# A change to a kernel

A Trainium2 kernel in Tile. Each change is traced through the code before it is run; then its result is given, and at the end why.

## The inputs

From the reference program:

~~~python
kernel_name = 'mk_seq_postln_d1_jaxref_r4_eff9ad'
_drawn_inputs = setup_inputs
def setup_inputs(seed: int=0):
    np.random.seed(seed)
    _w = jnp.asarray
    def _L0_attn_setup():
        import jax, jax.numpy as jnp
        import numpy as np
        import math
        def _alibi_slopes(n_heads):
            def pow2(n):
                start = 2 ** (-2 ** (-(math.log2(n) - 3)))
                return [start ** i for i in range(n)]
            if math.log2(n_heads).is_integer():
                slopes = pow2(n_heads)
            else:
                closest = 2 ** math.floor(math.log2(n_heads))
                slopes = pow2(closest) + _alibi_slopes(2 * closest).tolist()[0::2][:n_heads - closest]
            return np.asarray(slopes, dtype=np.float32)
        key = jax.random.key(seed)
        ks = jax.random.split(key, 4)
        B, L, D = (2, 512, 256)
        s = 1.0 / math.sqrt(D)
        return {'x': jax.random.normal(ks[0], (B, L, D), jnp.float32), 'Wqkv': jax.random.normal(ks[1], (D, 3 * D), jnp.float32) * s, 'bqkv': jnp.zeros((3 * D,), jnp.float32), 'Wout': jax.random.normal(ks[2], (D, D), jnp.float32) * s, 'bout': jnp.zeros((D,), jnp.float32)}
    _L0_attn_in = _L0_attn_setup()
    def _L0_ffn_setup():
        import math
        import jax, jax.numpy as jnp
        import numpy as np
        NUM_EXPERTS = 8
        TOP_K = 2
        CAPACITY_FACTOR = 1.0
        B, S, H, I = (4, 512, 256, 1024)
        key = jax.random.key(seed)
        k_x, k_rw, k_wi, k_wo = jax.random.split(key, 4)
        x = jax.random.normal(k_x, (B, S, H), dtype=jnp.float32)
        lim = math.sqrt(6.0 / (H + NUM_EXPERTS))
        router_w = jax.random.uniform(k_rw, (NUM_EXPERTS, H), minval=-lim, maxval=lim, dtype=jnp.float32)
        router_b = jnp.zeros((NUM_EXPERTS,), dtype=jnp.float32)
        experts_inter = jax.random.normal(k_wi, (NUM_EXPERTS - 1, H, I), dtype=jnp.float32) / math.sqrt(H)
        experts_out = jax.random.normal(k_wo, (NUM_EXPERTS - 1, I, H), dtype=jnp.float32) / math.sqrt(I)
        return {'x': x, 'router_w': router_w, 'router_b': router_b, 'experts_inter': experts_inter, 'experts_out': experts_out}
    _L0_ffn_in = _L0_ffn_setup()
    _d = {'L0_attn_x': _L0_attn_in['x'], 'L0_attn_Wqkv': _L0_attn_in['Wqkv'], 'L0_attn_bqkv': _L0_attn_in['bqkv'], 'L0_attn_Wout': _L0_attn_in['Wout'], 'L0_attn_bout': _L0_attn_in['bout'], 'L0_ffn_router_w': _L0_ffn_in['router_w'], 'L0_ffn_router_b': _L0_ffn_in['router_b'], 'L0_ffn_experts_inter': _L0_ffn_in['experts_inter'], 'L0_ffn_experts_out': _L0_ffn_in['experts_out']}
    _x0 = _d['L0_attn_x']
    _d['L0_attn_x'] = jax.random.normal(jax.random.fold_in(jax.random.key(seed), 1), (2, 2048, 256), dtype=_x0.dtype)
    del _x0
    return _d
def setup_inputs(seed=0):
    import zlib
    import numpy as np
    out = dict(_drawn_inputs(seed))
    spreads = {'L0_attn_bqkv': (0.0, 0.1), 'L0_attn_bout': (0.0, 0.1), 'L0_ffn_router_b': (0.0, 0.1)}
    factors = {}
    for name, (base, spread) in spreads.items():
        noise = np.random.default_rng([zlib.crc32(name.encode()), seed]).standard_normal(out[name].shape)
        drawn = base * np.exp(spread * noise) if base else spread * noise
        out[name] = jnp.asarray(drawn.astype(out[name].dtype))
    for name, factor in factors.items():
        out[name] = (out[name] * factor).astype(out[name].dtype)
    return out
~~~

## The kernel

This version passes the check below. Parts that the changes do not touch are left out, as marked.

~~~python
import math
from contextlib import ExitStack
import numpy as np
import concourse.bass as bass
import concourse.tile as tile
from concourse import mybir
from concourse._compat import with_exitstack
from concourse.bass_types import dram_disjoint_views
F32 = mybir.dt.float32
F32R = mybir.dt.float32r
I32 = mybir.dt.int32
U32 = mybir.dt.uint32
AF = mybir.ActivationFunctionType
ALU = mybir.AluOpType
AX = mybir.AxisListType
P = 128
B, L, D = 2, 2048, 256
H, HD = 16, 16
G = 4
HG = H // G
NT = B * L // P
TB = L // P
QB = 512
NQB = L // QB
NE, CAP, FF = 7, 512, 1024
NX = NE + 1
NSLOT = NE * CAP
NTOK = B * L
ROW = D + NE + 1
EPS = 1e-5
SMALL_SCORE, SMALL_V, ZERO_EXP, SHIFT = 16.0, 1e6, 88.0, 40.0
NE_COLS, E_ZERO = 960, 416
def alibi_slopes():
    start = 2 ** (-(2 ** (-(math.log2(H) - 3))))
    return np.asarray([start**i for i in range(H)], dtype=np.float32)
def shape_constants():
# ... lines 37 to 42 left out
        inside, before, behind = (pos >= lo) & (pos < hi), pos < lo, pos >= hi
# ... lines 44 to 69 left out
    small = np.concatenate(
        [
# ... lines 72 to 76 left out
            np.tile(NX - np.arange(NX), (P, 1)),
            np.tile(CAP * np.arange(NX), (P, 1)),
            np.tile(np.arange(NX) < NE, (P, 1)),
            (NSLOT + p)[:, None],
            np.tile(P * np.arange(8), (P, 1)),
# ... lines 82 to 85 left out
    return {
        "c_q": np.tile(q1, (HG, 1)),
        "c_k": np.tile(k1, (HG, 1)),
# ... lines 89 to 97 left out
):
    nc = tc.nc
    slopes = alibi_slopes()
    const = ctx.enter_context(tc.tile_pool(name="const", bufs=1))
    small = ctx.enter_context(tc.tile_pool(name="small", bufs=2))
    ps_st = ctx.enter_context(tc.tile_pool(name="ps_st", bufs=3, space=bass.MemoryType.PSUM))
    ps_acc = ctx.enter_context(tc.tile_pool(name="ps_acc", bufs=2, space=bass.MemoryType.PSUM))
    dram = ctx.enter_context(tc.tile_pool(name="dram", bufs=1, space=bass.MemoryType.DRAM))
    xbuf = dram.tile([NSLOT + 8 * P, ROW], F32, name="xbuf")
    xbuf_by = dram_disjoint_views(xbuf[:, :], 8)
    abuf = dram.tile([NTOK, D], F32, name="abuf")
    abuf_by = dram_disjoint_views(abuf[:, :], CAP // P)
    qd = [[[dram.tile([8, 2, HD, QB], F32, name=f"qd_{b}_{m}_{i}") for i in range(NQB)] for m in range(2)] for b in range(B)]
    kd = [[[dram.tile([8, 2, HD, 2, QB], F32, name=f"kd_{b}_{m}_{i}") for i in range(NQB)] for m in range(2)] for b in range(B)]
    vd = [[dram.tile([P, 4, D], F32, name=f"vd_{b}_{i}") for i in range(NQB)] for b in range(B)]
    def st_tile(name):
        return ps_st.tile([P, 2, QB], F32, tag="st", name=name)
    wqk_sb = const.tile([P, 2, 2, D], F32, name="wqk_sb")
    wv_sb = const.tile([P, 2, D], F32, name="wv_sb")
    wo_sb = const.tile([P, 2, D], F32, name="wo_sb")
    first_sb = const.tile([P, first.shape[1]], F32, name="first_sb")
    cs = const.tile([P, c_small.shape[1]], F32, name="cs")
    x_all = const.tile([P, NT, ROW], F32, name="x_all")
    p_rt = ctx.enter_context(tc.tile_pool(name="p_rt", bufs=2))
    p_xr = ctx.enter_context(tc.tile_pool(name="p_xr", bufs=1))
    pctx = ExitStack()
    p_x = pctx.enter_context(tc.tile_pool(name="p_x", bufs=2, side="right"))
    p_s = pctx.enter_context(tc.tile_pool(name="p_s", bufs=2, side="right"))
    p_s1 = pctx.enter_context(tc.tile_pool(name="p_s1", bufs=1, side="right"))
    actx = ExitStack()
    p_k = actx.enter_context(tc.tile_pool(name="p_k", bufs=3))
    p_q = actx.enter_context(tc.tile_pool(name="p_q", bufs=2))
    p_v = actx.enter_context(tc.tile_pool(name="p_v", bufs=2))
    p_e = actx.enter_context(tc.tile_pool(name="p_e", bufs=1))
    p_pr = actx.enter_context(tc.tile_pool(name="p_pr", bufs=6))
    p_t = actx.enter_context(tc.tile_pool(name="p_t", bufs=1))
    p_pair = actx.enter_context(tc.tile_pool(name="p_pair", bufs=4))
    def load_x(b, i):
        xb = p_x.tile([P, 2, QB], F32, tag="xb", name=f"xb_{b}_{i}")
        nc.sync.dma_start(out=xb, in_=xt[b].rearrange("(c p) l -> p c l", p=P)[:, :, i * QB : (i + 1) * QB])
        return xb
    w0_sb = p_xr.tile([P, 4 * ROW], F32, tag="xr", name="w0_sb")[:, 0 : 8 * P].rearrange(
# ... lines 140 to 151 left out
    fk_sb = const.tile([P, 2, 12, H], F32, name="fk_sb")
    bo_sb = const.tile([P, D], F32, name="bo_sb")
    rb_sb = const.tile([P, NX], F32, name="rb_sb")
    rw_sb = const.tile([P, 2, NX], F32, name="rw_sb")
# ... lines 156 to 158 left out
    def load_rest():
        nc.sync.dma_start(out=bo_sb, in_=bout.partition_broadcast(P))
        nc.sync.dma_start(out=wo_sb, in_=wo.rearrange("p (m e) -> p m e", m=2))
        nc.sync.dma_start(out=fk_sb, in_=c_fk)
        nc.sync.dma_start(out=cs, in_=c_small)
        nc.sync.dma_start(out=rb_sb, in_=rb.partition_broadcast(P))
        nc.sync.dma_start(out=rw_sb, in_=rw.rearrange("(c p) e -> p c e", p=P))
    def load_residual(i):
        xs = x_all[:, 4 * i : 4 * i + 4, 0:D]
        nc.sync.dma_start(out=xs, in_=xv[:, 4 * i : 4 * i + 4, :])
        nc.gpsimd.tensor_tensor(xs, xs, bo_sb.unsqueeze(1).to_broadcast([P, 4, D]), ALU.add)
        nc.gpsimd.tensor_copy(x_all[:, 4 * i : 4 * i + 4, D + NE].bitcast(U32), token[:, 4 * i : 4 * i + 4])
    def clear_slots():
        for e in range(NE):
            nc.sync.dma_start(out=xbuf[e * CAP : (e + 1) * CAP, :].rearrange("(s p) d -> p s d", p=P), in_=fill[0])
        nc.sync.dma_start(
            out=abuf[NTOK - QB : NTOK, :].rearrange("(s p) d -> p s d", p=P), in_=fill[0][:, :, 0:D]
        )
    def whole_bias():
        yield 0
        rows = p_pr.tile([P, 2, QB], F32, tag="pr", name="bv_rows")[:, :, 0:P]
        nc.vector.tensor_copy(rows, bv_sb.unsqueeze(2).to_broadcast([P, 2, P]))
        ps = st_tile("bo")
        for m in range(2):
            nc.tensor.matmul(ps[:, 0, 0:D], rows[:, m, :], wo_sb[:, m, :], start=(m == 0), stop=(m == 1))
        nc.vector.tensor_tensor(bo_sb, ps[:, 0, 0:D], bo_sb, ALU.add)
    def make_fill():
        fill.append(p_xr.tile([P, 4, ROW], F32, tag="xr", name="fill"))
        nc.gpsimd.memset(fill[0], 0.0)
        nc.gpsimd.tensor_copy(fill[0][:, :, D + NE].bitcast(U32), token[:, NT - 4 : NT])
    at = 0
    def part(n):
        nonlocal at
        at += n
        return cs[:, at - n : at]
    ident, ones, before = part(P), part(P), part(P)
# ... lines 195 to 198 left out
    keep_w = const.tile([P, NT], F32, name="keep_w")
    base = const.tile([P, 5, NX], F32, name="base")
    bad = const.tile([1, 2], F32, name="bad")
    n2 = const.tile([P, B, 2, 2, NQB], F32, name="n2")
    vm = const.tile([P, B, NQB, 2], F32, name="vm")
    def rstd(var, n, name):
        nv = small.tile([P, n], F32, tag=f"nv{n}", name=f"nv_{name}")
        s0 = small.tile([P, n], F32, tag=f"s0{n}", name=f"s0_{name}")
        r0 = small.tile([P, n], F32, tag=f"r0{n}", name=f"r0_{name}")
        nc.vector.tensor_scalar(nv, var, EPS, -0.5, ALU.add, ALU.mult)
        nc.vector.tensor_scalar(s0.bitcast(I32), nv.bitcast(I32), 1, None, ALU.arith_shift_right)
        nc.vector.tensor_scalar(
            r0.bitcast(I32), s0.bitcast(I32), -1.0, float(0x5F3759DF - 2**22 - 2**30), ALU.mult, ALU.add
        )
        for _ in range(3):
            if n == 1:
                nc.vector.scalar_tensor_tensor(s0, r0, nv, r0, ALU.mult, ALU.mult)
            else:
                nc.vector.tensor_mul(s0, r0, r0)
                nc.vector.tensor_mul(s0, s0, nv)
            nc.vector.scalar_tensor_tensor(r0, s0, 1.5, r0, ALU.add, ALU.mult)
        return r0
    def project_qk(b, m, i, xb, queue=nc.sync):
        n0 = f"{b}_{m}_{i}"
        hi = p_s.tile([P, 2, QB], F32R, tag="hi", name=f"hi_{n0}")
        lo = p_s.tile([P, 2, QB], F32R, tag="lo", name=f"lo_{n0}")
# ... lines 225 to 240 left out
        sq = p_s1.tile([P, 2, QB], F32, tag="sq", name=f"sq_{n0}")
# ... lines 242 to 244 left out
        ps = st_tile(f"nrm_{n0}")
# ... lines 246 to 257 left out
    def project_v(b, i, xb, keep=None, queue=nc.sync):
        vs = p_s.tile([P, 4, D], F32, tag="vs", name=f"vs_{b}_{i}")
# ... lines 260 to 281 left out
        queue.dma_start(out=vd[b][i], in_=vs)
        if keep is not None:
            keep(vs)
    def project_all(b):
        xb = load_x(b, 0)
        for i in range(NQB):
            xb_next = load_x(b, i + 1) if i + 1 < NQB else None
            yield 1
            for m in range(2):
                yield from project_qk(b, m, i, xb)
                yield 2
            yield from project_v(b, i, xb)
            yield 2
            xb = xb_next
    def find_flag():
        mx = small.tile([P, 2, B, 2], F32, tag="mx", name="mx")
        top = small.tile([P, 1], F32, tag="mxt", name="mxt")
        for a in range(2):
            nc.vector.tensor_reduce(mx[:, a, :, :], n2[:, :, :, a, :], AX.X, ALU.max)
        nc.vector.tensor_reduce(top, vm.rearrange("p b i h -> p (b i h)"), AX.X, ALU.max)
        yield 4
        ps = st_tile("flag_s")
        for a in range(2):
            nc.tensor.transpose(ps[0:4, a, 0:P], mx[:, a, :, :].rearrange("p b m -> p (b m)"), ident)
        nc.tensor.transpose(ps[0:1, 0, P : 2 * P], top, ident)
        by_head = small.tile([4, 2, 32], F32, tag="mxh", name="mxh")
        nc.vector.tensor_reduce(by_head, ps[0:4, :, 0:P].rearrange("p a (c h) -> p a h c", c=4), AX.X, ALU.max)
        nc.vector.tensor_tensor(by_head[:, 0, :], by_head[:, 0, :], by_head[:, 1, :], ALU.mult)
        high = small.tile([4, 1], F32, tag="mx4", name="mx4")
        nc.vector.tensor_reduce(high, by_head[:, 0, :], AX.X, ALU.max)
        nc.vector.tensor_scalar(high, high, 0.99 / (4 * SMALL_SCORE) ** 2 / 0.98, None, ALU.mult)
        two = small.tile([1, 2], F32, tag="two", name="two")
        nc.vector.tensor_reduce(two[:, 0:1], ps[0:1, 0, P : 2 * P], AX.X, ALU.max)
        nc.vector.tensor_scalar(two[:, 0:1], two[:, 0:1], 1.0 / SMALL_V**2, None, ALU.mult)
        yield 4
        ps = st_tile("flag_t")
        nc.tensor.transpose(ps[0:1, 0, 0:4], high, ident[0:4, 0:4])
        nc.vector.tensor_reduce(two[:, 1:2], ps[0:1, 0, 0:4], AX.X, ALU.max)
        one = small.tile([1, 1], F32, tag="one", name="one")
        nc.vector.tensor_reduce(one, two, AX.X, ALU.max)
        nc.vector.tensor_scalar(bad[:, 0:1], one, 1.0, None, ALU.is_gt)
    def reach(g, hp):
        return int((2 * SMALL_SCORE + ZERO_EXP) / slopes[4 * g + 2 * hp + 1]) + 1
# ... lines 325 to 345 left out
        after = []
# ... lines 347 to 353 left out
    def bins(found):
        made, fill = [[]], 0
        for kind, t, q0, q1 in found:
            if fill and (fill == QB or q1 - q0 == QB and kind != "E"):
                made.append([])
                fill = 0
            while q0 < q1:
                if fill == QB:
                    made.append([])
# ... lines 363 to 368 left out
    def mixed(others, own, n_behind):
        cut = len(others) - n_behind
        steps = others[:cut]
        for i in range(n_behind):
            steps += [own[i], others[cut + i]]
        return steps + own[n_behind:]
    def aligned(n, packed, kinds):
        one, two = packed
        spare = (len(two) - len(one)) // 2
        kind = "A" if n < NQB // 2 else "B"
        if kinds == "E":
            return [
# ... lines 381 to 385 left out
        if not spare:
            return mixed([[(0, b0, False), (1, b1, False)] for b0, b1 in zip(one, two)], own, 3)
        whole = [i for i, b_ in enumerate(two) if len(b_) == 1 and b_[0][0] == kind and b_[0][3] - b_[0][2] == QB]
        twice = whole[1 : 1 + 2 * spare]
        at_ = whole[0] + 1
# ... lines 391 to 394 left out
        ]
        return mixed(steps, own, 3 if n == 2 else 2)
    step = 0
    keys_in, queries_in, values_in = [0], [0], []
    waiting = []
    def later(gen, wait=0):
        waiting.append([step + wait, gen])
    def pump():
        for w in waiting:
            if w[0] <= step:
                try:
                    wait = next(w[1])
                except StopIteration:
                    waiting.remove(w)
                    return
                if wait is not None:
                    w[0] = step + wait
                    return
    def finish(gen):
        for w in [w for w in waiting if w[1] is gen]:
            waiting.remove(w)
        for _ in gen:
            pass
    def project_out(b, m, n, at_t):
        ps = st_tile(f"o_{b}_{m}_{n}").rearrange("p a (u e) -> p (a u) e", e=D)
        for u in range(4):
            nc.tensor.matmul(ps[:, u, :], at_t[:, u * P : (u + 1) * P], wo_sb[:, m, :], start=True, stop=True)
        xs = x_all[:, b * TB + 4 * n : b * TB + 4 * n + 4, 0:D]
        nc.vector.tensor_tensor(xs, ps, xs, ALU.add)
        if m == 1:
            yield from route(b, n)
        yield 0
    def unit_tiles(b, g):
        ks = [p_k.tile([P, L], F32R, tag="k", name=f"k_{b}_{g}_{hp}") for hp in range(2)]
        return ks, p_v.tile([P, TB, HG * HD], F32, tag="vu", name=f"vu_{b}_{g}")
    def load_keys(b, g, i, ks, queue=nc.sync):
        for hp in range(2):
            h0 = 4 * (g % 2) + 2 * hp
            last["k"] = queue.dma_start(
                out=ks[hp][:, i * QB : (i + 1) * QB].bitcast(F32),
                in_=kd[b][g // 2][i][h0 : h0 + 2].rearrange("h i d r c -> (h i d r) c"),
            )
    def load_values(b, g, i, vu):
        nc.sync.dma_start(
            out=vu[:, 4 * i : 4 * i + 4, :], in_=vd[b][i][:, :, g * HG * HD : (g + 1) * HG * HD]
        )
    def load_unit(b, g):
        ks, vu = unit_tiles(b, g)
        with tc.issue_after(last["q"].ins):
            for i in range(NQB):
                load_keys(b, g, i, ks)
            for i in range(NQB):
                load_values(b, g, i, vu)
        return ks, vu
    def load_tables(b, g, queue=nc.sync):
        e = p_e.tile([P, HG, NE_COLS], F32, tag="e", name=f"e_{b}_{g}")
        for j in range(0, HG, 2 if queue is nc.scalar else HG):
            hs = slice(j, j + (2 if queue is nc.scalar else HG))
            last["e"] = queue.dma_start(out=e[:, hs, :], in_=c_e[HG * g : HG * g + HG][hs].rearrange("h p x -> p h x"))
        f = None
        if g:
            f = p_e.tile([P, 2, QB], F32, tag="f", name=f"f_{b}_{g}")
            with tc.issue_after(last["q"].ins):
                nc.sync.dma_start(out=f, in_=c_fq[g])
        return e, f
    def load_q(b, g, n, queue=nc.sync):
        q = p_q.tile([P, 2, QB], F32R, tag="q", name=f"q_{b}_{g}_{n}")
        for hp in range(2):
            h0 = 4 * (g % 2) + 2 * hp
            rows = qd[b][g // 2][n][h0 : h0 + 2].rearrange("h r d c -> (h r d) c")
            last["q"] = queue.dma_start(
                out=q[:, hp, :].bitcast(F32), in_=rows.unsqueeze(1).to_broadcast([64, 2, QB])
            )
        return q
    def values(b, g, n, vu):
        va = p_v.tile([P, TB, HG, 32], F32, tag="va", name=f"va_{b}_{g}_{n}")
        v4 = vu.rearrange("p t (j d) -> p t j d", j=HG)
        if g == 0:
            nc.gpsimd.tensor_copy(va[:, :, :, 0:HD], v4)
            nc.gpsimd.memset(va[:, :, :, HD:32], 1.0)
            return va
        parts = []
        if n:
            parts.append((0, 4 * n, fk_sb[:, 0, 12 - 4 * n : 12, HG * g : HG * g + HG]))
        if n < NQB - 1:
            parts.append((4 * n + 4, TB, fk_sb[:, 1, 0 : 12 - 4 * n, HG * g : HG * g + HG]))
        for t0, t1, f in parts:
            fb = f.unsqueeze(3).to_broadcast([P, t1 - t0, HG, HD])
            nc.gpsimd.tensor_tensor(va[:, t0:t1, :, 0:HD], v4[:, t0:t1], fb, ALU.mult)
            nc.gpsimd.tensor_copy(va[:, t0:t1, :, HD:32], fb)
        d = slice(4 * n, 4 * n + 4)
        nc.gpsimd.tensor_copy(va[:, d, :, 0:HD], v4[:, d])
        nc.gpsimd.memset(va[:, d, :, HD:32], 1.0)
        return va
    pairs = {}
    pending = []
    def add_values(s):
        blk_, made = s
        n_most = max(len(b_) for _, b_, _, _ in made)
        for idx in range(n_most):
            for hp, bin_, pr, extra in made:
                if idx >= len(bin_):
                    continue
                kind, t, q0, q1, c0 = bin_[idx]
                while blk_["va"] is va_first and t // 4 not in values_in:
                    pump()
                for jj in range(2):
                    j = 2 * hp + jj
                    to, row = ("X", jj) if extra else (kind, j)
                    key = (to, j)
                    blk_["left"][key] -= q1 - q0
# ... lines 506 to 516 left out
    def block(b, g, n, ks, va, e_t, f_t, q_t):
        n0 = f"{b}_{g}_{n}"
# ... lines 519 to 523 left out
        for hp, bin_, extra in (s_ for s__ in steps for s_ in s__):
            for kind, _, q0, q1, _ in bin_:
                for jj in range(2):
                    key = ("X" if extra else kind, 2 * hp + jj)
                    left[key] = left.get(key, 0) + q1 - q0
        accs, sums, also = {}, [], []
        def acc(kind):
            if kind not in accs:
                accs[kind] = ps_acc.tile([P, QB], F32, tag="acc", name=f"acc_{n0}_{kind}")
            return accs[kind]
        def done(kind):
            a = accs.pop(kind)
            if kind == "X":
                f = f_t["BA".index("A" if n < NQB // 2 else "B")]
                w = p_t.tile([P, QB // 32, 32], F32, tag="turned", name=f"wX_{n0}").rearrange("p b r -> p (b r)")
                nc.vector.tensor_tensor(w[64:P, :], a[0:64, :], f[64:P, :], ALU.mult)
                also.append(w)
                return
            if kind in "BA":
                w = p_t.tile([P, QB], F32, tag=f"w{kind}", name=f"w{kind}_{n0}")
                nc.vector.tensor_tensor(w, a, f_t["BA".index(kind)], ALU.mult)
                if also and kind == ("A" if n < NQB // 2 else "B"):
                    nc.vector.tensor_tensor(w[64:P, :], w[64:P, :], also.pop()[64:P, :], ALU.add)
                sums.append(w)
# ... lines 548 to 554 left out
            turned = p_t.tile([P, QB // 32, 32], F32, tag="turned", name=f"turned_{n0}")
            nc.vector.transpose(turned.rearrange("p b r -> p (b r)"), r)
            rec = small.tile([P, QB // 32], F32, tag="rec", name=f"rec_{n0}")
            nc.vector.reciprocal(rec, turned[:, :, HD])
            half = g % 2
            if not half:
                pairs[b, n] = p_pair.tile([P, QB // 32, 2, HD], F32, tag="pair", name=f"pair_{n0}")
# ... lines 562 to 567 left out
            if half:
                at_t = p_t.tile([P, QB], F32, tag="at", name=f"at_{n0}")
# ... lines 570 to 573 left out
        for i, bins_ in enumerate(steps):
            made = []
            for hp, bin_, extra in bins_:
                ps = st_tile(f"s_{n0}_{i}_{hp}")
                w = bin_[-1][4] + bin_[-1][3] - bin_[-1][2]
                for kind, t, q0, q1, c0 in bin_:
                    while b == 0 and g == 0 and t // 4 not in keys_in:
                        pump()
                    for jj in range(2):
# ... lines 583 to 590 left out
                pr = p_pr.tile([P, 2, QB], F32, tag="pr", name=f"pr_{n0}_{i}_{hp}")
                nc.scalar.activation(pr[:, :, 0:w], ps[:, :, 0:w], AF.Exp, scale=1.0 / math.sqrt(HD))
                for kind, t, q0, q1, c0 in bin_:
                    if kind in "DE":
# ... lines 595 to 604 left out
    def route(b, n):
        last = (b, n) == (B - 1, NQB - 1)
        rests = (5, 2, 2, 5) if (b, n) == (B - 1, NQB - 2) else (7, 3, 3, 9)
        while len(routed) < NQB * b + n - 1:
            yield None
        t0 = b * TB + 4 * n
        n0 = f"{b}_{n}"
        mv = p_rt.tile([P, 4, 2], F32, tag="mv", name=f"mv_{n0}")
        for u in range(4):
            st6 = small.tile([P, 6], F32, tag="st6", name=f"st6_{n0}_{u}")
            nc.vector.bn_stats(st6, x_all[:, t0 + u, 0:D])
            nc.vector.bn_aggr(mv[:, u, :], st6)
        rs = rstd(mv[:, :, 1], 4, f"ln1_{n0}")
        for u in range(4):
            xs = x_all[:, t0 + u, 0:D]
            nc.vector.tensor_scalar(xs, xs, mv[:, u, 0:1], rs[:, u : u + 1], ALU.subtract, ALU.mult)
        yield rests[0]
        ps = st_tile(f"rt_{n0}")
        for u in range(4):
            for c in range(2):
                nc.tensor.transpose(
                    ps[:, c, u * P : (u + 1) * P], x_all[:, t0 + u, c * P : (c + 1) * P], ident
                )
        xr = p_xr.tile([P, 4, ROW], F32, tag="xr", name=f"xr_{n0}").rearrange("p u d -> p (u d)")[:, 0 : 2 * QB].rearrange("p (c l) -> p c l", c=2)
        nc.vector.tensor_copy(xr, ps)
        yield rests[1]
        pl = st_tile(f"lg_{n0}")
        for u in range(4):
            for c in range(2):
                nc.tensor.matmul(
                    pl[:, 0, u * NX : (u + 1) * NX],
                    xr[:, c, u * P : (u + 1) * P],
                    rw_sb[:, c, :],
                    start=(c == 0),
# ... lines 639 to 641 left out
        def wide(name):
            return p_rt.tile(full, F32, tag=name, name=f"{name}_{n0}")
        def thin(name):
            return p_rt.tile([P, 4], F32, tag=name, name=f"{name}_{n0}")
        def over_e(a):
            return a.unsqueeze(2).to_broadcast(full)
        def over_t(a):
            return a.unsqueeze(1).to_broadcast(full)
# ... lines 650 to 654 left out
        nc.vector.tensor_reduce(top, lg, AX.X, ALU.max)
        nc.vector.tensor_tensor(lg, lg, over_e(top), ALU.subtract)
        yield rests[2]
        nc.scalar.activation(lg, lg, AF.Exp)
        nc.vector.tensor_reduce(tot, lg, AX.X, ALU.add)
# ... lines 660 to 679 left out
        nc.vector.tensor_tensor(tmp, lg, mask, ALU.mult)
        nc.vector.tensor_scalar(keep_w[:, t0 : t0 + 4], tmp[:, :, NE], 1.0, None, ALU.add)
        if last:
            return
        nc.vector.tensor_copy(x_all[:, t0 : t0 + 4, D : D + NE], tmp[:, :, 0:NE])
        kept = p_xr.tile([P, 4, ROW], F32, tag="xr", name=f"kept_{n0}")[:, :, 0:D]
        nc.gpsimd.tensor_tensor(
            kept, x_all[:, t0 : t0 + 4, 0:D], keep_w[:, t0 : t0 + 4].unsqueeze(2).to_broadcast([P, 4, D]), ALU.mult
        )
        nc.sync.dma_start(out=abuf[t0 * P : t0 * P + QB, :].rearrange("(s p) d -> p s d", p=P), in_=kept)
        yield rests[3]
        while len(routed) < NQB * b + n:
            yield None
        ps = st_tile(f"cnt_{n0}")
# ... lines 694 to 710 left out
        slot_i = p_rt.tile([P, 2, 4], U32, tag="slot", name=f"slot_{n0}")
# ... lines 712 to 726 left out
        if (b, n) == (B - 1, NQB - 2):
            one = small.tile([1, 1], F32, tag="one", name="fill")
# ... lines 729 to 733 left out
    NC = FF // P
    def load_expert(e):
        w1_sb = p_w.tile([P, 2, FF], F32, tag="w1", name=f"w1_{e}")
        w2_sb = p_w.tile([P, NC, D], F32, tag="w2", name=f"w2_{e}")
        nc.sync.dma_start(out=w1_sb, in_=w1[e].rearrange("(c p) f -> p c f", p=P))
        nc.sync.dma_start(out=w2_sb, in_=w2[e].rearrange("(c p) d -> p c d", p=P))
        return w1_sb, w2_sb
    mctx = ExitStack()
    mctx.enter_context(tc.manual_schedule(engines={mybir.EngineType.PE, mybir.EngineType.Activation}))
# ... lines 743 to 745 left out
    va_first = p_v.tile([P, TB, HG, 32], F32, tag="va", name="va_0_0_0")
    nc.gpsimd.memset(va_first[:, :, :, HD:32], 1.0)
    def early(hp):
        ps = st_tile(f"qk0_{hp}")
# ... lines 750 to 752 left out
        for a in range(2):
            both = p_pr.tile([P, 2, QB], F32, tag="pr", name=f"both_{hp}_{a}")
# ... lines 755 to 766 left out
    def first_values(i):
        def keep(vs):
            nc.gpsimd.tensor_copy(
                va_first[:, 4 * i : 4 * i + 4, :, 0:HD],
                vs[:, :, 0 : HG * HD].rearrange("p t (j d) -> p t j d", j=HG),
            )
        for _ in project_v(0, i, xbs[i], keep):
            pass
        values_in.append(i)
    def next_x():
        if len(xbs) < 2 * NQB:
            xbs.append(load_x(0, len(xbs) % NQB))
# ... lines 779 to 792 left out
        for _ in range(2):
# ... lines 794 to 825 left out
    still = p_pr.tile([P, 2, QB], F32, tag="pr", name="still")
# ... lines 827 to 829 left out
    tiny = small.tile([1, 1], F32, tag="one", name="tiny")
    nc.scalar.activation(tiny, still[0:1, 0, 0:1], AF.Exp)
    q_first = p_q.tile([P, 2, QB], F32R, tag="q", name="q_0_0_0")
    first_tables = load_tables(0, 0, nc.scalar)
    for hp in range(2):
        early(hp)
# ... lines 836 to 841 left out
    make_fill()
    loaded = (ks, vu), first_tables, q_first
    second = project_all(1)
    for u, (b, g, blocks) in enumerate(units):
        (ks, vu), (e_t, f_t), q_t = loaded
        fs = None if f_t is None else (f_t[:, 0, :], f_t[:, 1, :])
        va = va_first if u == 0 else None
        for n in blocks:
            if u in (1, 2):
                with tc.issue_after(last["q"].ins):
                    load_residual(NQB * (u - 1) + n)
            if u == 1 and n == 2:
                with tc.issue_after(last["q"].ins):
                    clear_slots()
            if g or va is None:
                va = values(b, g, n, vu)
            if u == 0 and n + 1 in blocks:
                q_next = None
            elif n + 1 in blocks:
                q_next = load_q(b, g, n + 1)
            elif u + 1 < len(units):
                nb, ng, nblocks = units[u + 1]
                if (nb, ng) == (0, 2):
                    finish(other_half)
                if (nb, ng) == (1, 0):
                    finish(second)
                nxt = load_unit(nb, ng)
                q_next = load_q(nb, ng, nblocks[0])
            block(b, g, n, ks, va, e_t, fs, q_t)
            if q_next is None:
                while n + 1 not in queries_in:
                    pump()
                q_next = load_q(b, g, n + 1)
            q_t = q_next
        if u + 1 < len(units):
            loaded = nxt, load_tables(nb, ng), q_next
# ... lines 878 to 881 left out
        if (b, g) == (1, 0):
            pctx.close()
            p_w = ctx.enter_context(tc.tile_pool(name="p_w", bufs=2, side="right"))
            expert_w = {0: load_expert(0)}
            p_x0 = ctx.enter_context(tc.tile_pool(name="p_x0", bufs=1, side="right"))
    while pending:
        add_values(pending.pop(0))
    while len(routed) < B * NQB - 1:
        step += 1
        pump()
    while len(waiting) > 1:
        step += 1
        pump()
    actx.close()
    p_f = ctx.enter_context(tc.tile_pool(name="p_f", bufs=2))
    p_y = ctx.enter_context(tc.tile_pool(name="p_y", bufs=4))
    U = 8
    FIRST = 3
    of = out.rearrange("b (t p) d -> p (b t) d", p=P)
    out_rows = out.rearrange("b l d -> (b l) d")
    out_by = [out_rows] + dram_disjoint_views(out_rows, CAP // P - 1)
    def expert_x(e):
        xe = (p_f if e else p_x0).tile([P, CAP // P, ROW], F32, tag="xe", name=f"xe_{e}")
        nc.sync.dma_start(out=xe, in_=xbuf[e * CAP : (e + 1) * CAP, :].rearrange("(s p) d -> p s d", p=P))
        return xe
    def transpose_xe(e, xe):
        ps = st_tile(f"xep_{e}")
        for c in range(2):
            for s in range(CAP // P):
                nc.tensor.transpose(ps[:, c, s * P : (s + 1) * P], xe[:, s, c * P : (c + 1) * P], ident)
        xet = p_f.tile([P, 2, CAP], F32, tag="xet", name=f"xet_{e}")
        nc.vector.tensor_copy(xet, ps)
        to = p_y.tile([P, CAP // P], U32, tag="to", name=f"to_{e}")
        nc.vector.tensor_copy(to, xe[:, :, D + NE].bitcast(U32))
        return xet, to
    def gather_sums(e, to):
        sums = p_f.tile([P, CAP // P, D], F32, tag="sums", name=f"sums_{e}")
        for s in range(CAP // P):
            nc.gpsimd.indirect_dma_start(
                out=sums[:, s, :],
                out_offset=None,
                in_=abuf[:, :],
                in_offset=bass.IndirectOffsetOnAxis(ap=to[:, s : s + 1], axis=0),
            )
        return sums
    def scatter(rows, to, s, dst):
        nc.gpsimd.indirect_dma_start(
            out=dst,
            out_offset=bass.IndirectOffsetOnAxis(ap=to[:, s : s + 1], axis=0),
            in_=rows[:, s, :],
            in_offset=None,
        )
    def stats(xs, mv, name):
        for u in range(xs.shape[1]):
            st6 = small.tile([P, 6], F32, tag="st6", name=f"st6_{name}_{u}")
            nc.vector.bn_stats(st6, xs[:, u, :])
            nc.vector.bn_aggr(mv[:, u, :], st6)
    def normed(e, ye, s0, s1):
        n = s1 - s0
        mv = small.tile([P, n, 2], F32, tag=f"mve{n}", name=f"mve_{e}_{s0}")
        stats(ye[:, s0:s1, :], mv, f"e{e}_{s0}")
        rs = rstd(mv[:, :, 1], n, f"e{e}_{s0}")
        for s in range(s0, s1):
            nc.vector.tensor_scalar(
                zs[e][:, s, :], ye[:, s, :], mv[:, s - s0, 0:1], rs[:, s - s0 : s - s0 + 1], ALU.subtract, ALU.mult
            )
    chunks = [range(i, min(i + U, NT - 4)) for i in range(0, NT - 4, U)] + [range(NT - 4, NT)]
    rows, scales = {}, {}
    def read_sums():
        for i, ts in enumerate(chunks[:-1]):
            y = p_y.tile([P, U, D], F32, tag="y", name=f"y_{i}")
            rows[i] = y[:, 0 : len(ts), :]
            nc.sync.dma_start(
                out=rows[i], in_=abuf[ts[0] * P : (ts[-1] + 1) * P, :].rearrange("(s p) d -> p s d", p=P)
            )
    def take_stats(i, half):
        n = len(chunks[i])
        if half == 0:
            scales[i] = small.tile([P, n, 2], F32, tag=f"mv2{n}", name=f"mv2_{i}")
        part_ = range(4 * half, min(4 * half + 4, n))
        if i == len(chunks) - 1 and half == 0:
            rows[i] = x_all[:, NT - 4 : NT, 0:D]
            for u in range(4):
# ... lines 965 to 969 left out
        if half == 1:
            mv = scales[i]
            rs = rstd(mv[:, :, 1], n, f"ln2_{i}")
            off = small.tile([P, n], F32, tag=f"off2{n}", name=f"off2_{i}")
            nc.vector.scalar_tensor_tensor(off, mv[:, :, 0], -1.0, rs, ALU.mult, ALU.mult)
            scales[i] = rs, off
    def apply(i):
        rs, off = scales[i]
        for u in range(len(chunks[i])):
            xs = rows[i][:, u, :]
            nc.scalar.activation(xs, xs, AF.Identity, bias=off[:, u : u + 1], scale=rs[:, u : u + 1])
        nc.scalar.dma_start(out=of[:, chunks[i][0] : chunks[i][-1] + 1, :], in_=rows[i])
    def scatter_out(e):
        for s in range(CAP // P):
            scatter(zs[e], tos[e], s, out_by[s])
    between = {}
    def put(e, slot, *call):
        between.setdefault((e, slot), []).append(call)
# ... lines 988 to 995 left out
    def run(e, slot):
        for call in between.pop((e, slot), ()):
            call[0](*call[1:])
# ... lines 999 to 1003 left out
    for e in range(NE):
# ... lines 1005 to 1009 left out
        ht = p_f.tile([P, NC, CAP], F32, tag="ht", name=f"ht_{e}")
# ... lines 1011 to 1028 left out
        ye = p_f.tile([P, CAP // P, D], F32, tag="ye", name=f"ye_{e}")
        if e >= FIRST:
            zs[e] = p_y.tile([P, CAP // P, D], F32, tag="zs", name=f"zs_{e}")
# ... lines 1032 to 1046 left out
        if e + 1 < NE:
            xe, xet, to = xe_next, xet_next, to_next
            sums = gather_sums(e + 1, to)
            if e >= FIRST:
                normed(e, ye, 0, CAP // P)
    while waiting:
        step += 1
        pump()
    mctx.close()
@with_exitstack
def general_path(ctx, tc, x, wq, wk, wv, wo, bq, bk, bv, bout, rw, rb, w1, w2, c_q, c_k, c_dist, c_small, out):
    nc = tc.nc
    slopes = alibi_slopes()
    const = ctx.enter_context(tc.tile_pool(name="g_const", bufs=1))
    small = ctx.enter_context(tc.tile_pool(name="g_small", bufs=2))
    ps_st = ctx.enter_context(tc.tile_pool(name="g_ps_st", bufs=3, space=bass.MemoryType.PSUM))
    ps_acc = ctx.enter_context(tc.tile_pool(name="g_ps_acc", bufs=2, space=bass.MemoryType.PSUM))
    dram = ctx.enter_context(tc.tile_pool(name="g_dram", bufs=1, space=bass.MemoryType.DRAM))
    xbuf = dram.tile([NSLOT + P, D], F32, name="gp_xbuf")
    ybuf = dram.tile([NSLOT + P, D], F32, name="gp_ybuf")
    def st_tile(name):
        return ps_st.tile([P, 2, QB], F32, tag="st", name=name)
    x_all = const.tile([P, NT, D], F32, name="gp_x_all")
    cs = const.tile([P, c_small.shape[1]], F32, name="gp_cs")
# ... lines 1071 to 1073 left out
    wq_sb = const.tile([P, 2, G, P], F32, name="gp_wq_sb")
    wk_sb = const.tile([P, 2, G, P], F32, name="gp_wk_sb")
    wv_sb = const.tile([P, 2, D], F32, name="gp_wv_sb")
    wo_sb = const.tile([P, G, D], F32, name="gp_wo_sb")
# ... lines 1078 to 1080 left out
    bq_sb = const.tile([P, G], F32, name="gp_bq_sb")
    bk_sb = const.tile([P, G], F32, name="gp_bk_sb")
    nc.scalar.dma_start(out=bq_sb, in_=bq)
    nc.scalar.dma_start(out=bk_sb, in_=bk)
    cq_sb = const.tile([P, L], F32, name="gp_cq_sb")
    ck_sb = const.tile([P, L], F32, name="gp_ck_sb")
# ... lines 1087 to 1090 left out
    bv_sb = const.tile([P, D], F32, name="gp_bv_sb")
    bo_sb = const.tile([P, D], F32, name="gp_bo_sb")
    rb_sb = const.tile([P, NX], F32, name="gp_rb_sb")
# ... lines 1094 to 1096 left out
    dist_sb = const.tile([P, 4, QB], F32, name="gp_dist_sb")
    nc.scalar.dma_start(out=dist_sb, in_=c_dist.rearrange("p (o q) -> p o q", o=4))
    nc.scalar.dma_start(out=wo_sb, in_=wo.rearrange("p (g e) -> p g e", g=G))
    rw_sb = const.tile([P, 2, NX], F32, name="gp_rw_sb")
    nc.scalar.dma_start(out=rw_sb, in_=rw.rearrange("(c p) e -> p c e", p=P))
    at = 0
    def part(n):
        nonlocal at
        at += n
        return cs[:, at - n : at]
    ident, ones, before = part(P), part(P), part(P)
    heads, kscale = part(32), part(G)
    rank, first_slot, computes, spare = part(NX), part(NX), part(NX), part(1)
    zero = const.tile([P, 4, D], F32, name="gp_zero")
# ... lines 1111 to 1114 left out
    slot_i = const.tile([P, NT, 2], U32, name="gp_slot_i")
    weight = const.tile([P, NT, 2], F32, name="gp_weight")
    keep_w = const.tile([P, NT], F32, name="gp_keep_w")
    base = const.tile([P, NX], F32, name="gp_base")
    nc.vector.memset(base, 0.0)
    def rstd(var, n, name):
        ve = small.tile([P, n], F32, tag=f"ve{n}", name=f"gp_ve_{name}")
        s0 = small.tile([P, n], F32, tag=f"s0{n}", name=f"gp_s0_{name}")
        r0 = small.tile([P, n], F32, tag=f"r0{n}", name=f"gp_r0_{name}")
        nc.vector.tensor_scalar(ve, var, EPS, None, ALU.add)
        nc.scalar.activation(s0, ve, AF.Sqrt)
        nc.vector.reciprocal(r0, s0)
        nc.vector.tensor_mul(ve, ve, r0)
        nc.vector.tensor_add(s0, s0, ve)
        nc.vector.reciprocal(r0, s0)
        nc.vector.tensor_scalar(r0, r0, 2.0, None, ALU.mult)
        return r0
    p_rt = ctx.enter_context(tc.tile_pool(name="g_p_rt", bufs=1))
    actx = ExitStack()
    p_xt = actx.enter_context(tc.tile_pool(name="g_p_xt", bufs=1))
    p_qk = actx.enter_context(tc.tile_pool(name="g_p_qk", bufs=2))
    p_pr = actx.enter_context(tc.tile_pool(name="g_p_pr", bufs=3))
    p_one = actx.enter_context(tc.tile_pool(name="g_p_one", bufs=1))
    xts = {}
    def transpose_x(b):
        xt = p_xt.tile([P, 2, L], F32, tag="xt", name=f"gp_xt_{b}")
# ... lines 1141 to 1151 left out
    def project(b, g):
# ... lines 1153 to 1155 left out
        n0 = f"{b}_{g}"
        qt = p_qk.tile([P, L], F32, tag="qt", name=f"gp_qt_{n0}")
        kt = p_qk.tile([P, L], F32, tag="kt", name=f"gp_kt_{n0}")
        va = p_qk.tile([P, TB, HG, 32], F32, tag="va", name=f"gp_va_{n0}")
        kx = p_one.tile([P, L], F32, tag="kx", name=f"gp_kx_{n0}")
# ... lines 1161 to 1170 left out
        ps = st_tile(f"gp_v_{n0}")
# ... lines 1172 to 1191 left out
    def shift(b, g, qt, kt):
        n0 = f"{b}_{g}"
        for t in range(TB):
            mx = small.tile([P, HG, NQB], F32, tag="mx", name=f"gp_mx_{n0}_{t}")
# ... lines 1196 to 1218 left out
            top = small.tile([P, HG], F32, tag="top", name=f"gp_top_{n0}_{t}")
            row = small.tile([P, HG, 32], F32, tag="row", name=f"gp_row_{n0}_{t}")
# ... lines 1221 to 1227 left out
    def attend(b, g, qt, kt, va, at_t, n):
        n0 = f"{b}_{g}_{n}"
        acc = ps_acc.tile([P, QB], F32, tag="acc", name=f"gp_acc_{n0}")
        for t in range(TB):
            for hp in range(2):
# ... lines 1233 to 1252 left out
                pr = p_pr.tile([P, 2, QB], F32, tag="pr", name=f"gp_pr_{n0}_{t}_{hp}")
# ... lines 1254 to 1259 left out
        den = p_one.tile([P, QB], F32, tag="den", name=f"gp_den_{n0}")
# ... lines 1261 to 1263 left out
    def project_out(b, g, at_t):
        for i in range(TB // 4):
            ps = st_tile(f"gp_o_{b}_{g}_{i}").rearrange("p a (u e) -> p (a u) e", e=D)
            for u in range(4):
                t = 4 * i + u
                nc.tensor.matmul(ps[:, u, :], at_t[:, t * P : (t + 1) * P], wo_sb[:, g, :], start=True, stop=True)
            xs = x_all[:, b * TB + 4 * i : b * TB + 4 * i + 4, :]
            nc.vector.tensor_tensor(xs, ps, xs, ALU.add)
    def route(b):
        t0 = b * TB
        mv = p_rt.tile([P, TB, 2], F32, tag="mv", name=f"gp_mv_{b}")
        for t in range(TB):
            st6 = small.tile([P, 6], F32, tag="st6", name=f"gp_st6_{b}_{t}")
            nc.vector.bn_stats(st6, x_all[:, t0 + t, :])
            nc.vector.bn_aggr(mv[:, t, :], st6)
        rs = rstd(mv[:, :, 1], TB, f"ln1_{b}")
        lg = p_rt.tile([P, TB, NX], F32, tag="lg", name=f"gp_lg_{b}")
        for i in range(TB // 4):
# ... lines 1282 to 1288 left out
            xr = p_rt.tile([P, 2, QB], F32, tag="xr", name=f"gp_xr_{b}_{i}")
# ... lines 1290 to 1307 left out
        def wide(name):
            return p_rt.tile(full, F32, tag=name, name=f"gp_{name}_{b}")
        def thin(name):
            return p_rt.tile([P, TB], F32, tag=name, name=f"gp_{name}_{b}")
        def over_e(a):
            return a.unsqueeze(2).to_broadcast(full)
        def over_t(a):
            return a.unsqueeze(1).to_broadcast(full)
# ... lines 1316 to 1339 left out
        ps = st_tile(f"gp_cnt_{b}")
# ... lines 1341 to 1343 left out
        cnt = p_rt.tile([P, NX, TB], F32, tag="cnt", name=f"gp_cnt_{b}")
        inc = p_rt.tile([P, NX, TB], F32, tag="inc", name=f"gp_inc_{b}")
# ... lines 1346 to 1385 left out
    for u, (b, g) in enumerate(units):
        qt, kt, va = made
        shift(b, g, qt, kt)
        at_t = p_qk.tile([P, L], F32, tag="at", name=f"gp_at_{b}_{g}")
# ... lines 1390 to 1398 left out
    p_w = ctx.enter_context(tc.tile_pool(name="g_p_w", bufs=2))
    p_f = ctx.enter_context(tc.tile_pool(name="g_p_f", bufs=2))
    NC = FF // P
    for e in range(NE):
        w1_sb = p_w.tile([P, 2, FF], F32, tag="w1", name=f"gp_w1_{e}")
        w2_sb = p_w.tile([P, NC, D], F32, tag="w2", name=f"gp_w2_{e}")
        nc.sync.dma_start(out=w1_sb, in_=w1[e].rearrange("(c p) f -> p c f", p=P))
        nc.scalar.dma_start(out=w2_sb, in_=w2[e].rearrange("(c p) d -> p c d", p=P))
        xe = p_f.tile([P, CAP // P, D], F32, tag="xe", name=f"gp_xe_{e}")
        nc.sync.dma_start(out=xe, in_=xbuf[e * CAP : (e + 1) * CAP, :].rearrange("(s p) d -> p s d", p=P))
        ps = st_tile(f"gp_xep_{e}")
# ... lines 1410 to 1412 left out
        xet = p_f.tile([P, 2, CAP], F32, tag="xet", name=f"gp_xet_{e}")
        nc.vector.tensor_copy(xet, ps)
        ht = p_f.tile([P, NC, CAP], F32, tag="ht", name=f"gp_ht_{e}")
# ... lines 1416 to 1430 left out
        ps = st_tile(f"gp_y_{e}").rearrange("p a (u d) -> p (a u) d", d=D)
# ... lines 1432 to 1436 left out
        ye = p_f.tile([P, CAP // P, D], F32, tag="ye", name=f"gp_ye_{e}")
        nc.scalar.copy(ye, ps)
        nc.sync.dma_start(out=ybuf[e * CAP : (e + 1) * CAP, :].rearrange("(s p) d -> p s d", p=P), in_=ye)
    of = out.rearrange("b (t p) d -> p (b t) d", p=P)
    p_y = ctx.enter_context(tc.tile_pool(name="g_p_y", bufs=8))
    for i in range(NT // 4):
        mv = small.tile([P, 4, 2], F32, tag="mv2", name=f"gp_mv2_{i}")
        for u in range(4):
# ... lines 1445 to 1447 left out
            for k in range(2):
                y = p_y.tile([P, D], F32, tag="y", name=f"gp_y_{t}_{k}")
# ... lines 1450 to 1459 left out
            st6 = small.tile([P, 6], F32, tag="st6", name=f"gp_st6o_{t}")
            nc.vector.bn_stats(st6, xs)
            nc.vector.bn_aggr(mv[:, u, :], st6)
        rs = rstd(mv[:, :, 1], 4, f"ln2_{i}")
# ... lines 1464 to 1467 left out
def heads_apart(a):
    a = a.reshape(*a.shape[:-1], H, HD)
    return np.concatenate([a, np.zeros_like(a)], axis=-1).reshape(*a.shape[:-2], H * 32)
# ... lines 1471 to 1488 left out
def kernel(**inputs):
# ... lines 1490 to 1517 left out
    args = {k: nc.dram_tensor(f"in_{k}", v.shape, F32, kind="ExternalInput").ap() for k, v in arrays.items()}
    out = nc.dram_tensor("out_0", (B, L, D), F32, kind="ExternalOutput").ap()
# ... lines 1520 to 1523 left out
    with tile.TileContext(nc) as tc, tc.tile_pool(name="flags", bufs=1) as flags:
        flag = flags.tile([1, 1], I32, name="flag")
# ... lines 1526 to 1535 left out
~~~

## The check

Each version is built for the chip and then run in the instruction-level simulator with its race detector on. The run must end, and the outputs must be finite and agree with the reference within bounds. A version can fail by a data race, a semaphore race, a deadlock, NaN or inf, wrong values, a read of memory that it has not written, or a refusal by the build. The simulator fills memory that was never written with NaN and refuses most reads of bytes that still belong to an earlier tile. Tile gives a tile its slot at its first write; tiles of one tag take their slots in the order in which the code first writes them, while other ready work may be reordered; a deadlock over slots is found when the kernel is built. The race detector takes semaphore waits and drains, with what follows from them, as order. Queue order serves between TensorE's matmuls and transposes, except in the row-tile case below; on another engine it does not order a compute instruction's write after an earlier compute instruction's read, whatever the distance. It also counts as data races, when nothing orders them, two engines on one PSUM bank and 32-partition quadrant, reads included; two matmuls from different row tiles of one tiling mode into one bank and quadrant; and two Pool instructions in which different Q7 cores both read or both write the same 16 partitions, the cores being counted from each operand's start partition. A wait on an engine's compute instruction covers its earlier compute instructions. Most reads of SBUF or PSUM bytes last written under another tensor's name are refused, padding included.

## Change 1, to the kernel above

~~~diff
--- before.py
+++ after.py
@@ -395,6 +395,7 @@
         ]
         return mixed(steps, own, 3 if n == 2 else 2)
     step = 0
+    at_unit = 0
     keys_in, queries_in, values_in = [0], [0], []
     waiting = []
     def later(gen, wait=0):
@@ -446,8 +447,8 @@
             for i in range(NQB):
                 load_values(b, g, i, vu)
         return ks, vu
-    def load_tables(b, g, queue=nc.sync):
-        e = p_e.tile([P, HG, NE_COLS], F32, tag="e", name=f"e_{b}_{g}")
+    def load_tables(b, g, queue=nc.sync, pool=None):
+        e = (pool or p_e).tile([P, HG, NE_COLS], F32, tag="e", name=f"e_{b}_{g}")
         for j in range(0, HG, 2 if queue is nc.scalar else HG):
             hs = slice(j, j + (2 if queue is nc.scalar else HG))
             last["e"] = queue.dma_start(out=e[:, hs, :], in_=c_e[HG * g : HG * g + HG][hs].rearrange("h p x -> p h x"))
@@ -607,6 +608,8 @@
         rests = (5, 2, 2, 5) if (b, n) == (B - 1, NQB - 2) else (7, 3, 3, 9)
         while len(routed) < NQB * b + n - 1:
             yield None
+        while (b, n) in ((0, 2), (0, 3)) and at_unit <= G:
+            yield None
         t0 = b * TB + 4 * n
         n0 = f"{b}_{n}"
         mv = p_rt.tile([P, 4, 2], F32, tag="mv", name=f"mv_{n0}")
@@ -615,10 +618,19 @@
             nc.vector.bn_stats(st6, x_all[:, t0 + u, 0:D])
             nc.vector.bn_aggr(mv[:, u, :], st6)
         rs = rstd(mv[:, :, 1], 4, f"ln1_{n0}")
-        for u in range(4):
-            xs = x_all[:, t0 + u, 0:D]
-            nc.vector.tensor_scalar(xs, xs, mv[:, u, 0:1], rs[:, u : u + 1], ALU.subtract, ALU.mult)
-        yield rests[0]
+        if b == 0:
+            off = p_rt.tile([P, 4], F32, tag="off", name=f"off_{n0}")
+            nc.vector.scalar_tensor_tensor(off, mv[:, :, 0], -1.0, rs, ALU.mult, ALU.mult)
+            yield 5
+            for u in range(4):
+                xs = x_all[:, t0 + u, 0:D]
+                nc.scalar.activation(xs, xs, AF.Identity, bias=off[:, u : u + 1], scale=rs[:, u : u + 1])
+            yield 2
+        else:
+            for u in range(4):
+                xs = x_all[:, t0 + u, 0:D]
+                nc.vector.tensor_scalar(xs, xs, mv[:, u, 0:1], rs[:, u : u + 1], ALU.subtract, ALU.mult)
+            yield rests[0]
         ps = st_tile(f"rt_{n0}")
         for u in range(4):
             for c in range(2):
@@ -626,7 +638,10 @@
                     ps[:, c, u * P : (u + 1) * P], x_all[:, t0 + u, c * P : (c + 1) * P], ident
                 )
         xr = p_xr.tile([P, 4, ROW], F32, tag="xr", name=f"xr_{n0}").rearrange("p u d -> p (u d)")[:, 0 : 2 * QB].rearrange("p (c l) -> p c l", c=2)
-        nc.vector.tensor_copy(xr, ps)
+        if b == 0:
+            nc.scalar.copy(xr, ps)
+        else:
+            nc.vector.tensor_copy(xr, ps)
         yield rests[1]
         pl = st_tile(f"lg_{n0}")
         for u in range(4):
@@ -843,6 +858,7 @@
     loaded = (ks, vu), first_tables, q_first
     second = project_all(1)
     for u, (b, g, blocks) in enumerate(units):
+        at_unit = u
         (ks, vu), (e_t, f_t), q_t = loaded
         fs = None if f_t is None else (f_t[:, 0, :], f_t[:, 1, :])
         va = va_first if u == 0 else None
@@ -855,6 +871,8 @@
                     clear_slots()
             if g or va is None:
                 va = values(b, g, n, vu)
+            if (b, g, n) == (1, 0, 0):
+                tables = load_tables(1, 1)
             if u == 0 and n + 1 in blocks:
                 q_next = None
             elif n + 1 in blocks:
@@ -867,6 +885,11 @@
                     finish(second)
                 nxt = load_unit(nb, ng)
                 q_next = load_q(nb, ng, nblocks[0])
+                if (nb, ng) == (1, 0):
+                    pctx.close()
+                    ectx = ExitStack()
+                    p_e2 = ectx.enter_context(tc.tile_pool(name="p_e2", bufs=1, side="right"))
+                    tables = load_tables(1, 0, pool=p_e2)
             block(b, g, n, ks, va, e_t, fs, q_t)
             if q_next is None:
                 while n + 1 not in queries_in:
@@ -874,13 +897,13 @@
                 q_next = load_q(b, g, n + 1)
             q_t = q_next
         if u + 1 < len(units):
-            loaded = nxt, load_tables(nb, ng), q_next
+            loaded = nxt, tables if (nb, ng) in ((1, 0), (1, 1)) and u < 5 else load_tables(nb, ng), q_next
         if (b, g) == (0, 1):
             later(second)
         if (b, g) == (0, G - 1):
             later(find_flag())
         if (b, g) == (1, 0):
-            pctx.close()
+            ectx.close()
             p_w = ctx.enter_context(tc.tile_pool(name="p_w", bufs=2, side="right"))
             expert_w = {0: load_expert(0)}
             p_x0 = ctx.enter_context(tc.tile_pool(name="p_x0", bufs=1, side="right"))
~~~

### Trace

1. Hunks in diff order.
 - `at_unit = 0`: a new variable of the fast path, read by `route`.
 - `load_tables(..., pool=None)`: the `e` tile may come from another pool.
 - A second gate in `route`, for (0,2) and (0,3), until `at_unit > G` (G = 4).
 - For b = 0, normalisation goes from VectorE to ScalarE Identity. New tile `off` in `p_rt`; waits 5 and 2 replace `rests[0]` = 7.
 - For b = 0, the copy of `rt` PSUM into `xr` (`p_xr`, `bufs=1`, tag `xr`) moves to `nc.scalar.copy`.
 - `at_unit = u` per unit; `load_tables(1, 1)` early at (1,0,0); `pctx` closed before the last block of the unit before (1,0), with `p_e2` opened on the right; the `loaded` line picks `tables`; `ectx.close()` replaces `pctx.close()`.

2. Does `route` see updates of `at_unit`? Both assignments sit in the body of the fast-path function and `route` is a closure in it, so it reads the current value. No `nonlocal` is needed for a read. This closes.

3. Is `off` legal and written first? It is [P, 4] F32, written by `scalar_tensor_tensor(off, mv[:, :, 0], -1.0, rs, ...)`, which makes -mean*rs. The activation computes `x*rs + off`, equal to (x - mean)*rs. The Trainium skill's ScalarE page allows per-partition pointer scale and bias, and ScalarE may read PSUM, so the `xr` copy is legal too. Values agree, apart from rounding.

4. Tables. At the last block of (0,3), `nb, ng` = (1, 0), so `finish(second)` runs, `pctx` closes, and `e_1_0` loads into `p_e2`: 4 * 960 * 4 = 15360 bytes per partition. The pools just closed hold at least `xb` 2*4096, `hi` and `lo` 4*4096 and `vs` 2*4096, that is 32768 bytes, plus `sq`. It fits. With g = 0, `f` is None. At the end of that unit `tables` is the (1,0) pair. At (1,0,0) it becomes the (1,1) pair, which the end of u = 4 picks by `u < 5`. The `units` list is left out; the use of `u < 5` and of `at_unit <= G` fits (1,0) being u = 4.

5. Does the early `load_tables(1, 1)` stall the sync queue for ever? `e_1_1` waits for the readers of `e_0_3`, and `f_1_1` for `done` of the last (0,3) block. At worst the `load_q(1,0,1)` that follows waits behind them on the queue. The block (1,0,0) has its q already from the unit before, and its steps pop `pending`, so the old readers precede any need for q (1,0,1). Parts of `block` and `add_values` are left out, but no cycle shows here.

6. `p_w` after `ectx.close()`: `load_expert(0)` reuses the bytes of `e_1_0`, whose readers are traced in block(1,0,*) before the close. Tile adds the wait. No fault seen.

7. Now the gate. `pump` runs through `waiting`; a generator that yields None is passed over, and one that yields a number gets `w[0] = step + wait` and `pump` returns. So each call advances one generator. Before the change, (0,2) and (0,3) entered `route` when their own `project_out` came due, about a block apart. Now both wait for u = 5.
 By then, (0,0) and (0,1) have had the rest of u = 3 and the whole of u = 4. A route of b = 0 takes about 5+2+3+3+9 = 22 steps, so `len(routed)` should be 2, and the first gate of (0,3), `len(routed) < 2`, no longer holds it. The append to `routed` is in left-out lines.

8. First trips at u = 5, with s the first due step and one `pump` per step (its call in `block` or `add_values` is in left-out lines).
 - s: (0,2) does stats, yields 5.
 - s+1: (0,2) is not due; (0,3) does stats, yields 5. The `p_rt` tags have two slots, so this fits.
 - s+5: (0,2) Identity, yields 2. s+6: (0,3) Identity, yields 2.
 - s+7: (0,2) takes `rt_0_2`, transposes, allocates `xr_0_2`, ACT copies, yields `rests[1]` = 3.
 - s+8: (0,3) takes `rt_0_3`, transposes, allocates `xr_0_3`, ACT copies.
 - s+10: (0,2) takes `lg_0_2` and its matmuls read `xr_0_2`.
 If (0,3) came first in `waiting`, the names swap and the pattern stays. A pump every second step gives copies at s+8 and s+10 and the read at s+12: the same overlap.

9. Who frees the one `xr` slot? `xr_0_3` needs `xr_0_2` released, and its last readers are the `lg_0_2` matmuls at s+10 on PE. `tc.manual_schedule(engines={PE, Activation})` keeps PE and ACT in code order, as its name and use suggest. So ACT stops at the copy of `xr_0_3` at s+8, and every Exp traced after it waits behind it.
 Can PE reach the `lg_0_2` matmuls? `ps_st` has `bufs=3` for tag `st`. `rt_0_3` holds one slot until the stopped copy reads it. Each step writes score tiles, up to two (hp 0 and 1), and each is freed only by its Exp on ACT. The scores of s+8 take the two other slots. The scores of s+9 need a third, whose release is an Exp behind the stopped copy. `lg_0_2` itself also needs an `st` slot.
 So ACT waits for PE's `lg_0_2` matmuls, PE waits for an `st` slot, and that slot waits for ACT: a cycle.

10. Was the same overlap harmless with VectorE? There `nc.vector.tensor_copy(xr, ps)` is not on a manually scheduled engine. The copy could wait while ACT ran its Exps, and PE continued on the other two slots to `lg`. The move to ACT is what closes the cycle, with the gate bringing the two routes one step apart.

11. Might something separate the two? Later entries in `waiting`, such as `project_out(1, 0, n)`, come behind both and get a pump only when neither is due. Only `len(routed) < 2` at u = 5 would hold (0,3) back. u = 4 has four blocks of several steps each (`reach` is 241 and 481 keys for g = 0), about 30 steps against the 22 of a route, so that is unlikely but rests partly on left-out lines.

12. Weighing. Spaces, operands, names and table loads hold. The one fault is the slot cycle over `xr` (`bufs=1`) between ACT and PE with the `st` slots, which the build would find as a deadlock. The doubt is the exact pump cadence and the state of `routed`. The forecast is a deadlock.

Verdict before the run: it deadlocks (chance of passing: 23 in 100).

### Result

The version deadlocked.

~~~text
DeadlockException: Deadlock detected!
Tile e_1_2_6546 (needed by I-6547, InstDMACopy from kernel.py::454) is waiting for a slot of tag 'e' of pool 'p_e' (bufs=1); all of that tag's slots are held by e_1_1_4865.
Tile q_1_1_2_5850 (needed by I-5851, InstDMACopy from kernel.py::466) is waiting for a slot of tag 'q' of pool 'p_q' (bufs=2); all of that tag's slots are held by q_1_1_0_5382, q_1_1_1_5537.
Tile va_1_1_2_6277 (needed by I-6278, InstTensorTensor from kernel.py::484) is waiting for a slot of tag 'va' of pool 'p_v' (bufs=2); all of that tag's slots are held by va_1_1_0_5532, va_1_1_1_5843.
Tile w1_2_9530 (needed by I-9532, InstDMACopy from kernel.py::753) is waiting for a slot of tag 'w1' of pool 'p_w' (bufs=2); all of that tag's slots are held by w1_0_5525, w1_1_9384.
Tile w2_2_9531 (needed by I-9533, InstDMACopy from kernel.py::754) is waiting for a slot of tag 'w2' of pool 'p_w' (bufs=2); all of that tag's slots are held by w2_0_5526, w2_1_9385.
Tile xr_0_3_5787 (needed by I-5788, InstTensorCopy from kernel.py::642) is waiting for a slot of tag 'xr' of pool 'p_xr' (bufs=1); all of that tag's slots are held by xr_0_2_5752.
Tile s_1_1_0_10_0_5805 (needed by I-5806, InstMatmult from kernel.py::585) is waiting for a slot of tag 'st' of pool 'ps_st' (bufs=3); all of that tag's slots are held by rt_0_3_5778, s_1_1_0_9_0_5789, s_1_1_0_9_1_5795.
If the tiles on a line above must be live at the same time, raise bufs= for their tag or give some of them another tag.
  line 1547, in kernel: with tile.TileContext(nc) as tc, tc.tile_pool(name="flags", bufs=1) as flags:
~~~

## Trying a fix

Steps 7 to 9 found it: the second gate lets both routes start at unit 5. `xr_0_3_5787` waits for `xr_0_2_5752` in the one `xr` slot, at I-5788, which the change put on ScalarE. The three `st` slots are held by `rt_0_3_5778`, `s_1_1_0_9_0_5789` and `s_1_1_0_9_1_5795`, as forecast. The repair keeps the two routes apart.

~~~diff
--- before.py
+++ after.py
@@ -609,5 +609,5 @@
         while len(routed) < NQB * b + n - 1:
             yield None
-        while (b, n) in ((0, 2), (0, 3)) and at_unit <= G:
+        while (b, n) in ((0, 2), (0, 3)) and (at_unit <= G or len(routed) < n):
             yield None
         t0 = b * TB + 4 * n
~~~

Route (0,3) now starts only after (0,2) is routed, so the `lg_0_2` matmuls precede the ScalarE copy of `xr_0_3` in code order and no longer need an instruction behind it. No bytes are added. Two routes take likely about 44 steps, before route (1,0) begins in unit 7. The risks are the left-out append to `routed`, the wait for `kept_0_2` in the same slot, and a hidden fault in the early table loads. Chance of passing: 72 in 100.

The patched version passed the check.

The pass confirms that holding (0,3) back ends the deadlock; no run tested the same wait for (0,2) alone, and the patched version was not run on a chip. The patch cures the fault with more order than needed: `xr_0_2` needed the slot only until the `lg_0_2` matmuls, yet the overlap of the two routes is given up whole. That `len(routed)` counts finished routes rests on left-out lines. Route (0,1) has no such gate, and (1,0) may enter `route` before (0,3) is routed; the spacing of blocks for the first and of units for the second likely protects them.

## Why change 1 failed

The rule comes from the code's `manual_schedule` and `bufs` lines: an instruction on `Activation` or `PE` cannot be passed by those traced after it, so its slot must come free without work that waits behind it, on its own engine or through another. Before the change, `nc.vector.tensor_copy(xr, ps)` ran on VectorE, which is not in `manual_schedule`; it could wait while ACT ran its Exps. The gate was absent then too; no run shows whether the two routes overlapped.

On a chip. The build stops while the instructions are being ordered, so no program exists and nothing reaches a chip.

The trace in hindsight. Steps 8 and 9 decided it, and the message bears out their slot holders.

Step 8 is false in "a pump every second step gives copies at s+8 and s+10": with (0,2) first in `waiting`, (0,2) copies at s+8, (0,3) runs its Identity at s+10, (0,2) reads in `lg` at s+12, and (0,3) copies at s+14, so that cadence has no overlap.

Step 11 is false in "241 and 481 keys": `slopes[1]` is 0.7071 and `slopes[3]` 0.3536, so `reach` gives 170 and 340.

The pump cadence, the append to `routed` and the unit order rested on left-out lines. The names in the message settle that both routes overlapped in block (1,1,0). The patched version, which changes only the gate, passed, so the overlap was needed for the deadlock.

To carry over. When the first write of a tile moves to an engine under `manual_schedule`, or a new gate lets two users of its slots overlap, trace whether the slot's release needs work that waits behind that write, counting the PSUM slots left.
